# A change to a kernel

A Trainium2 kernel in raw Bass. Each change is traced through the code before it is run; then its result is given, and at the end why.

## The inputs

From the reference program:

~~~python
kernel_name = 'mk_gnn_resnorm_d4_gnn_r32_f0b73e'
~~~

The reference program's inputs, by name, type and shape:

~~~text
x: float32 [3125, 128]
src: int32 [100000]
dst: int32 [100000]
edge_attr_32: float32 [100000, 32]
edge_type_9: int32 [100000]
edge_weight: float32 [100000]
L0_gnn_W1: float32 [128, 128]
L0_gnn_b1: float32 [128]
L0_gnn_W2: float32 [128, 128]
L0_gnn_b2: float32 [128]
L1_gnn_Wq: float32 [128, 128]
L1_gnn_bq: float32 [128]
L1_gnn_Wk: float32 [128, 128]
L1_gnn_bk: float32 [128]
L1_gnn_Wv: float32 [128, 128]
L1_gnn_bv: float32 [128]
L1_gnn_We: float32 [32, 128]
L1_gnn_Wskip: float32 [128, 128]
L1_gnn_bskip: float32 [128]
L1_gnn_W1: float32 [128, 128]
L1_gnn_b1: float32 [128]
L1_gnn_W2: float32 [128, 128]
L1_gnn_b2: float32 [128]
L3_gnn_weights: float32 [3, 18, 128, 128]
L3_gnn_biases: float32 [3, 18, 128]
~~~

## The kernel

This version passes the check below. Parts that the changes do not touch are left out, as marked.

~~~python
from contextlib import ExitStack
import numpy as np
import concourse.bass as bass
from concourse import mybir
ALU = mybir.AluOpType
ACT = mybir.ActivationFunctionType
F32 = mybir.dt.float32
I32 = mybir.dt.int32
U16 = mybir.dt.uint16
BF16 = mybir.dt.bfloat16
AX = mybir.AxisListType
P = 128
D = 128
# ... lines 14 to 16 left out
ROWS = BLOCKS * P
# ... lines 18 to 24 left out
GROUP = 8
SLOTS = 64
RING = SLOTS // GROUP
# ... lines 28 to 30 left out
PAIR_BLOCKS = -(-PAIRS_PAD // P)
PAIR_COLS = PAIR_BLOCKS * P
HEADS = 4
HEAD = D // HEADS
EDGE_DIM = 32
# ... lines 36 to 42 left out
NODES = 5
WINDOWS = ROWS // NODES
CHUNK_W = 4
REGIONS = 4
SPLITS = -(-WINDOWS // CHUNK_W)
REGION = CHUNK_W * 2 * P
KEYS = NODES * BLOCKS
W_WAYS = 4
W_GROUPS = -(-(TILES + WINDOWS - 1) // GROUP)
# ... lines 52 to 60 left out
BANK = 512
# ... lines 62 to 72 left out
    def sb(self, name, shape, dt=F32):
        return self.stack.enter_context(self.nc.sbuf_tensor(name, shape, dt))
# ... lines 75 to 79 left out
    def __init__(self, eng, sem, start=0):
        self.eng, self.sem, self.start, self.n = eng, sem, start, 0
# ... lines 82 to 87 left out
def load_and_record(nc, S, dram, w):
    with ExitStack() as stack:
# ... lines 90 to 96 left out
        filled, loaded, placed = m.sem("filled"), m.sem("loaded"), m.sem("placed")
# ... lines 98 to 100 left out
        blank, raw_in, in_place, turned, kept = m.sem("w_blank"), m.sem("raw_in"), S["w_in_place"], m.sem("w_turned"), m.sem("w_kept")
# ... lines 102 to 144 left out
        def _(act):
# ... lines 146 to 164 left out
            for k, name in enumerate(("L1_gnn_bq", "L1_gnn_bk", "L1_gnn_bv", "L1_gnn_bskip", "L0_gnn_b2", "L1_gnn_b2")):
                act.dma_start(S["b_row"][:, k * D:(k + 1) * D],
                              w[name].rearrange("(a d) -> a d", a=1).to_broadcast([P, D])).then_inc(in_place, 16)
# ... lines 168 to 170 left out
            act.dma_start(dram["attr"][E:EDGES, :], S["zero"][0:EDGES - E, 0:EDGE_DIM]).then_inc(moved, 16)
# ... lines 172 to 176 left out
        def _(dve):
# ... lines 178 to 183 left out
            dve.memset(S["w_e"][:, :], 0.0).then_inc(blank, 1)
# ... lines 185 to 193 left out
            link(dve.tensor_copy(flag_f[:, :], S["ps"][0:1, 0:1]))
# ... lines 195 to 197 left out
            dve.tensor_copy(S["w_l0"][:, :], S["ps"][:, BANK:BANK + 2 * D]).then_inc(kept, 1)
            dve.wait_ge(kept, 1)
        @block.tensor
        def _(pe):
            pe.wait_ge(counted, 1)
            pe.wait_ge(placed, 4)
            pe.matmul(S["ps"][:, 0:1], S["ones"][:, :], nfall[:, :], start=True, stop=True).then_inc(summed, 1)
# ... lines 205 to 208 left out
def sort_by_key(nc, S, name, field, keys, shift):
    with ExitStack() as stack:
# ... lines 211 to 214 left out
        ones = m.sb(name + "_one", [P, TILES])
# ... lines 216 to 223 left out
        STEPS = 5
        block = stack.enter_context(nc.Block())
        @block.vector
        def _(dve):
# ... lines 228 to 237 left out
            with dve.Fori(0, keys) as i:
                step = Chain(dve, order, i * STEPS + done)
                step(dve.tensor_scalar(mask[:, :], key[:, :], k_now[:, 0:1], None, ALU.is_equal))
                dve.tensor_tensor_scan(rank[:, :], ones[:, :], mask[:, :], 0.0, ALU.mult, ALU.add).then_inc(ranked, 1)
                dve.wait_ge(prefixed, i + 1)
                step(dve.tensor_tensor(first[:, :], S["ps"][:, 0:1], total[:, :], ALU.add))
                step(dve.tensor_tensor(total[:, :], S["ps"][:, 1:2], total[:, :], ALU.add))
# ... lines 245 to 252 left out
        def _(pe):
            with pe.Fori(0, keys) as i:
# ... lines 255 to 257 left out
                pe.matmul(S["ps"][:, 1:2], S["ones"][:, :], last, start=True, stop=True).then_inc(prefixed, 1)
def scatter_records(nc, S, name, target, attr_from=None, attr_to=None):
    with ExitStack() as stack:
# ... lines 261 to 265 left out
        sent = [m.sem(f"{name}_sent{h}") for h in range(2)]
# ... lines 267 to 271 left out
        def _(pool):
            def one_round(i, again):
                for h in range(2):
                    if again:
                        pool.wait_ge(sent[h], i * per)
# ... lines 277 to 286 left out
                    for j in range(h * SCAT, (h + 1) * SCAT):
                        pool.indirect_dma_start(
                            out=target, out_offset=bass.IndirectOffsetOnAxis(ap=place[:, j:j + 1], axis=0),
                            in_=carry[:, j * REC:(j + 1) * REC], in_offset=None).then_inc(sent[h], 16)
                        if attr_from is not None:
                            pool.indirect_dma_start(
                                out=attr_to, out_offset=bass.IndirectOffsetOnAxis(ap=place[:, j:j + 1], axis=0),
                                in_=feats[:, j * EDGE_DIM:(j + 1) * EDGE_DIM], in_offset=None).then_inc(sent[h], 16)
# ... lines 295 to 297 left out
            for h in range(2):
                pool.wait_ge(sent[h], SCAT_ROUNDS * per)
        if attr_from is not None:
# ... lines 301 to 305 left out
            def _(sp):
                sp.wait_ge(aside, 16)
                whole = attr_from.rearrange("(p c) d -> p c d", p=P)
                def one_round(i, again):
                    for h in range(2):
                        if again:
                            sp.wait_ge(sent[h], i * per)
                        sp.dma_start(feats[:, h * SCAT * EDGE_DIM:(h + 1) * SCAT * EDGE_DIM].rearrange("p (c d) -> p c d", d=EDGE_DIM),
# ... lines 314 to 331 left out
class Stair:
    def __init__(self, m, S, name, per, pair_blocks, outputs, stored=False):
        self.name, self.per, self.blocks, self.outputs, self.stored = name, per, pair_blocks, outputs, stored
        self.windows = per != P
        self.cols = pair_blocks * P
# ... lines 337 to 339 left out
        self.nodes = m.sb(name + "_nodes", [P, self.cols]) if stored else None
        self.high_i = m.sb(name + "_highi", [P, self.cols], I32) if self.windows else None
        self.high = m.sb(name + "_high", [P, self.cols]) if self.windows else None
# ... lines 343 to 353 left out
        self.split = m.sb(name + "_split", [P, SPLIT_BLOCKS]) if self.windows else None
        self.columns = m.sb(name + "_columns", [P, self.steps_of])
        self.turned_columns = m.sb(name + "_rowsteps", [self.steps_of, P], I32)
def index_stage(nc, S, dram, tag, node_field, records, specs, send=None):
    with ExitStack() as stack:
        m = Memory(nc, stack)
# ... lines 360 to 365 stand in the diff
        got = [m.sem(f"{tag}_got{k}") for k in range(len(stairs))]
        order, built, turned, kept, filed, saved = (m.sem(tag + n) for n in (
            "_order", "_built", "_turned", "_kept", "_filed", "_saved"))
        outputs = [(s, array, what) for s in stairs for array, what in s.outputs]
        iotas = sum(4 if s.windows else 3 for s in stairs)
        block = stack.enter_context(nc.Block())
        def turn_of(n, cols):
            return S["ps"][:, (n % 2) * 4 * BANK:(n % 2) * 4 * BANK + cols]
# ... lines 374 to 395 left out
        def _(sp):
            for k, s in enumerate(stairs):
                sp.wait_ge(listed, k + 1)
                sp.dma_start(S[s.name + "_steps"][0:1, :].rearrange("o (c p) -> o c p", p=P), s.turned_columns[:, :]).then_inc(filed, 16)
            sent = 0
            for n, (s, array, what) in enumerate(outputs):
                if s.stored and what == "local":
                    sp.wait_ge(built, n + 1)
                    sp.dma_start(dram["loc"].rearrange("(b p) e -> p b e", p=P),
# ... lines 405 to 411 stand in the diff
        @block.vector
        def _(dve):
            link = Chain(dve, order)
            def climb_of(s, k):
                blocks = s.blocks
                if s.windows:
                    link(dve.tensor_scalar_mul(s.held[:, 0:SPLIT_BLOCKS], s.split[:, :], float(s.per)))
                    for c in range(SPLIT_BLOCKS):
                        link(dve.tensor_scalar(below[:, :], S["ps"][:, 0:TILES], s.held[:, c:c + 1], 0.0, ALU.is_lt, ALU.add,
                                               accum_out=s.count[:, blocks + c:blocks + c + 1]))
                link(dve.tensor_tensor(s.climb[:, :], s.climb[:, :], S["ps"][:, 0:TILES], ALU.add))
# ... lines 423 to 452 left out
            dve.wait_ge(spread, 1)
# ... lines 454 to 456 left out
            for k, s in enumerate(stairs):
                dve.wait_ge(flipped, k + 1)
                dve.tensor_copy(s.turned_columns[:, :], S["ps"][0:s.steps_of, (3 + 4 * k) * BANK:(3 + 4 * k) * BANK + P]).then_inc(listed, 1)
            n = 0
            for k, s in enumerate(stairs):
# ... lines 462 to 465 left out
                    link(dve.tensor_scalar(s.high_i[:, :], s.high_i[:, :], 7, None, ALU.arith_shift_right))
                    link(dve.tensor_copy(s.high[:, :], s.high_i[:, :]))
                    hv = s.high[:, :].rearrange("p (b e) -> p b e", e=P)
                spread_base = s.base[:, :].unsqueeze(2).to_broadcast([P, s.blocks, P])
                for array, what in s.outputs:
                    w = wide[:, n % 2, 0:s.cols].rearrange("p (b e) -> p b e", e=P)
# ... lines 472 to 478 stand in the diff
                        link(dve.tensor_copy(w, f[:, :, :, 0]))
                    elif what == "low":
                        link(dve.scalar_tensor_tensor(w, hv, -float(P), f[:, :, :, 0], ALU.mult, ALU.add))
                    elif what == "key":
                        link(dve.tensor_tensor(w, f[:, :, :, node_field], spread_base, ALU.subtract))
                        link(dve.scalar_tensor_tensor(w, w, float(BLOCKS), hv, ALU.mult, ALU.add))
                    elif what == "weight":
# ... lines 486 to 491 stand in the diff
        @block.tensor
        def _(pe):
            for lo in range(0, TILES, BANK):
                last = pe.matmul(S["ps"][:, lo:min(lo + BANK, TILES)], S["ones"][0:1, :], S["firsts"][0:1, lo:min(lo + BANK, TILES)],
                                 start=True, stop=True)
            last.then_inc(spread, 1)
            for k, s in enumerate(stairs):
                pe.wait_ge(stepped, k + 1)
                pe.transpose(S["ps"][0:s.steps_of, (3 + 4 * k) * BANK:(3 + 4 * k) * BANK + P], s.columns[:, :], S["ident"][:, :]).then_inc(flipped, 1)
            pe.wait_ge(listed, len(stairs))
            for n, (s, array, what) in enumerate(outputs):
                pe.wait_ge(built, n + 1)
                if n >= 2:
                    pe.wait_ge(kept, n - 1)
                for c in range(s.blocks):
                    last = pe.transpose(turn_of(n, s.cols)[:, c * P:(c + 1) * P], wide[:, n % 2, c * P:(c + 1) * P], S["ident"][:, :])
                last.then_inc(turned, 1)
        @block.scalar
        def _(act):
            for n, (s, array, what) in enumerate(outputs):
                act.wait_ge(turned, n + 1)
                act.activation(array[:, :], turn_of(n, s.cols), ACT.Copy).then_inc(kept, 1)
            act.wait_ge(kept, len(outputs))
def sort_by_block(nc, S, dram):
    DIGITS = ((0, 12, 4096.0), (32, 6, 64.0), (64, 0, 1.0))
    ROWS3 = 96
    PIECES = [(lo, min(lo + BANK, TILES)) for lo in range(0, TILES, BANK)]
    with ExitStack() as stack:
# ... lines 520 to 527 left out
        ones = m.sb("sb_ones", [ROWS3, TILES])
        column = m.sb("sb_column", [ROWS3, TILES])
        through = m.sb("sb_through", [ROWS3, TILES])
        first = m.sb("sb_first", [ROWS3, 1])
        before = m.sb("sb_before", [ROWS3, 1])
# ... lines 533 to 535 left out
        order, ready, marked, added, asked, told, split, spread, ranked, chose = (m.sem("sb_" + n) for n in (
            "order", "ready", "marked", "added", "asked", "told", "split", "spread", "ranked", "chose"))
        moved, fetched = m.sem("sb_moved"), m.sem("sb_fetched")
        rv = S["rec"][:, :].rearrange("p (c r) -> p c r", r=REC)
        ps = S["ps"]
        block = stack.enter_context(nc.Block())
        def rank(k):
            return ps[:, (2 + 2 * (k % 2)) * BANK:(2 + 2 * (k % 2)) * BANK + TILES]
        @block.vector
        def _(dve):
# ... lines 546 to 557 left out
            for lo, shift, value in DIGITS:
                dve.tensor_scalar_mul(digit_of[lo:lo + 32, :], S["ident"][lo:lo + 32, lo:lo + BLOCKS], value).then_inc(ready, 1)
                dve.memset(before[lo:lo + 32, :], float(EDGES * (lo // 32))).then_inc(ready, 1)
            dve.memset(ones[:, :], 1.0).then_inc(ready, 1)
            dve.wait_ge(ready, 9)
            dve.wait_ge(added, 1)
            link(dve.tensor_copy(column[:, :], ps[0:ROWS3, 0:TILES]))
            link(dve.tensor_tensor_scan(through[:, :], ones[:, :], column[:, :], 0.0, ALU.mult, ALU.add))
            dve.engine_nop().then_inc(asked, 1)
            dve.wait_ge(told, 1)
            link(dve.tensor_tensor(first[:, :], ps[0:ROWS3, 6 * BANK:6 * BANK + 1], before[:, :], ALU.subtract))
# ... lines 569 to 598 left out
        def _(act):
            act.wait_ge(ready, 8)
            act.activation(chosen[:, :, :], digit_of[:, :].unsqueeze(2).to_broadcast([ROWS3, BLOCKS, P]), ACT.Copy).then_inc(spread, 1)
        @block.tensor
        def _(pe):
# ... lines 604 to 608 left out
            last.then_inc(added, 1)
# ... lines 610 to 613 left out
            pe.wait_ge(spread, 1)
# ... lines 615 to 622 left out
def send_some(pool, S, dram, first, last):
    for c in range(first, last):
        pool.indirect_dma_start(out=dram["rec_by_src"], out_offset=bass.IndirectOffsetOnAxis(ap=S["pos"][:, c:c + 1], axis=0),
                                in_=S["rec"][:, c * REC:(c + 1) * REC], in_offset=None).then_inc(S["sent"], 16)
def send_records(pool, S, dram, stage):
    first, last = part_of(stage)
    send_some(pool, S, dram, first, last)
    if last == TILES:
        pool.wait_ge(S["sent"], 16 * TILES)
def link_nodes(nc, S, dram):
    WHOLE, REST = divmod(W_GROUPS, W_WAYS)
    MAIN = KEYS // 16 * 16
    with ExitStack() as stack:
# ... lines 636 to 642 left out
        paired, cleared, blank, marked = (m.sem("ln_" + n) for n in ("paired", "cleared", "blank", "marked"))
        heated = [m.sem(f"ln_heated{q}") for q in range(W_WAYS)]
        evicted, saved = ([m.sem(f"ln_{n}{r}") for r in range(REGIONS)] for n in ("evicted", "saved"))
        ps, steps = S["ps"], S["win_steps"]
        block = stack.enter_context(nc.Block())
        @block.gpsimd
        def _(pool):
# ... lines 650 to 652 left out
            for c in range(PAIR_BLOCKS):
                sent = first + 2 * c * part
# ... lines 655 to 665 left out
        def _(dve):
            dve.memset(zero[:, :], 0.0).then_inc(blank, 1)
            dve.memset(ps[:, :], 0.0).then_inc(blank, 1)
            def group(i, q):
                cols = bass.ds(i * (W_WAYS * GROUP) + q * GROUP, GROUP)
                dve.wait_ge(paired, i * W_WAYS + q + 1)
                dve.tensor_tensor(low[:, q, :, 0:P], S["col"][:, :].unsqueeze(1).to_broadcast([P, GROUP, P]),
                                  S["win_lo"][:, cols].unsqueeze(2).to_broadcast([P, GROUP, P]), ALU.is_equal).then_inc(marked, 1)
                dve.tensor_tensor(hot[:, q], S["col"][:, 0:KEYS].unsqueeze(1).to_broadcast([P, GROUP, KEYS]),
                                  S["win_key"][:, cols].unsqueeze(2).to_broadcast([P, GROUP, KEYS]), ALU.is_equal).then_inc(heated[q], 1)
                dve.wait_ge(marked, i * W_WAYS + q + 1)
                dve.tensor_tensor(low[:, q, :, P:2 * P], low[:, q, :, 0:P],
                                  S["win_w"][:, cols].unsqueeze(2).to_broadcast([P, GROUP, P]), ALU.mult).then_inc(heated[q], 1)
# ... lines 679 to 731 left out
def linked_sum(nc, S, dram, tag, which, weights=None, biases=None):
    WAYS = 4
    with ExitStack() as stack:
# ... lines 735 to 738 left out
        cleared, summed, copied, counted = (m.sem(f"{tag}_{n}") for n in ("cleared", "summed", "copied", "counted"))
        ps, half = S["ps"], ROWS // 2
# ... lines 741 to 801 left out
def gather_sum(nc, S, dram, tag, name, table, index, second=None):
    width, WAYS = D, 4
    GROUPS = -(-PAIRS // GROUP)
    TILE_GROUPS = -(-TILES // GROUP)
    WHOLE, REST = divmod(GROUPS, RING)
    back = second is not None
    shift = 0 if back else TILE_GROUPS % RING
    earlier = [0 if back else 16 * sum(min(GROUP, TILES - g * GROUP) for g in range(r, TILE_GROUPS, RING)) for r in range(RING)]
    got, landed = S["got"], S["landed"]
    with ExitStack() as stack:
        m = Memory(nc, stack)
        hot = m.sb(tag + "_hot", [P, WAYS, GROUP, P])
        summed, heated = ([m.sem(f"{tag}_{n}{q}") for q in range(WAYS)] for n in ("summed", "hot"))
        cleared, numbered = m.sem(tag + "_cleared"), m.sem(tag + "_numbered")
        loc, ps = S[name + "_loc"], S["ps"]
        iota = ps[:, 7 * BANK:7 * BANK + P]
        area = ps[:, 7 * BANK + P:7 * BANK + P + PIECE]
        if back:
            y = m.sb(tag + "_y", [P, 2, HW])
            product, biased = m.sem(tag + "_product"), m.sem(tag + "_biased")
            saved = [m.sem(f"{tag}_saved{k}") for k in range(2)]
            s = Stair(m, S, "src", P, PAIR_BLOCKS, None)
            firsts = m.sb("si_firsts", [1, TILES])
            wide = S["rec"][:, 0:2 * PAIR_COLS].rearrange("p (n c) -> p n c", n=2)
# ... lines 826 to 828 left out
            fetched, stored, carried, ready, climbing, tiled, got_rows, stepped, flipped, listed, order, packed, built, flat, placed, filed = (
# ... lines 830 to 1046 left out
        last = dve.bn_stats(S["stats"][:, b, :], t[:, b * D:(b + 1) * D])
# ... lines 1048 to 1050 left out
        last = dve.bn_aggr(S["moments"][:, b, :], S["stats"][:, b, :])
# ... lines 1052 to 1056 left out
        last = dve.tensor_scalar(out_of(b), t[:, b * D:(b + 1) * D], S["moments"][:, b, 0:1],
                                 S["rstd"][:, b:b + 1], ALU.subtract, ALU.mult)
# ... lines 1059 to 1061 left out
def mlp_layer(nc, S, dram, tag, first):
    with ExitStack() as stack:
# ... lines 1064 to 1074 left out
        averaged, turned, kept, hidden, active, product, biased, gelued, rooted, order, normed = (
            m.sem(f"{tag}_{n}") for n in ("averaged", "turned", "kept", "hidden", "active", "product", "biased",
                                          "gelued", "rooted", "order", "normed"))
        ps, half = S["ps"], CW // 2
# ... lines 1079 to 1161 left out
def mlp_and_linked_sum(nc, S, dram, weights, biases):
    WAYS, WIDE = 4, 4
    cuts = [0] + list(range(1, BLOCKS, WIDE)) + [BLOCKS]
    chunks = list(zip(cuts[:-1], cuts[1:]))
    with ExitStack() as stack:
        m = Memory(nc, stack)
        own = m.sb("f_links", [P, WAYS // 2, ROWS])
# ... lines 1169 to 1174 left out
        cleared, summed, turned, kept, hidden, active, product, biased, gelued, varied, rooted, order, normed = (
            m.sem("f_" + n) for n in ("cleared", "summed", "turned", "kept", "hidden", "active", "product", "biased",
                                      "gelued", "varied", "rooted", "order", "normed"))
        ps, half = S["ps"], ROWS // 2
# ... lines 1179 to 1188 left out
        def load(eng, b, lo, hi):
            if b < BLOCKS:
                if b >= WAYS:
                    eng.wait_ge(summed, b - WAYS + 1)
                eng.dma_start(links[b % WAYS][:, lo:hi], table[b * P:(b + 1) * P, lo:hi]).then_inc(landed[b % WAYS], 16)
        @block.sync
        def _(sp):
# ... lines 1196 to 1199 left out
            sp.dma_start(S["ms_b"][:, :], biases[last].rearrange("(a r) h -> a (r h)", a=1).to_broadcast([P, RW])).then_inc(S["ms_loaded"], 16)
# ... lines 1201 to 1205 left out
        def _(act):
            def keep(c):
                act.wait_ge(turned, c + 1)
                act.activation(agg_t[:, 0:width(c)], area(c), ACT.Copy).then_inc(kept, 1)
# ... lines 1210 to 1231 left out
        def _(pe):
# ... lines 1233 to 1238 left out
            def widen(c):
                pe.wait_ge(kept, c + 1)
                pe.matmul(area(c), w1, agg_t[:, 0:width(c)], start=True, stop=True).then_inc(hidden, 1)
            def narrow(c):
# ... lines 1243 to 1245 left out
                last.then_inc(product, 1)
# ... lines 1247 to 1256 left out
            pe.wait_ge(cleared, 1)
# ... lines 1258 to 1266 left out
        def _(dve):
            link = Chain(dve, order)
            dve.memset(ps[:, 0:BLOCKS * D], 0.0).then_inc(cleared, 1)
            dve.memset(var[:, :], 1.0).then_inc(cleared, 1)
            dve.wait_ge(cleared, 2)
            for c, (lo, hi) in enumerate(chunks):
                n, now = hi - lo, t[:, 0:width(c)]
                dve.wait_ge(product, c + 1)
                dve.tensor_tensor(now.rearrange("p (b d) -> p b d", d=D), area(c).rearrange("p (b d) -> p b d", d=D),
                                  b2.unsqueeze(1).to_broadcast([P, n, D]), ALU.add).then_inc(biased, 1)
# ... lines 1277 to 1294 left out
def project(nc, S, dram):
    with ExitStack() as stack:
# ... lines 1297 to 1299 left out
        turned, kept, product, split, drained = (m.sem("qkv_" + n) for n in ("turned", "kept", "product", "split", "drained"))
        saved = [m.sem(f"qkv_saved{k}") for k in range(2)]
        ps = S["ps"]
        outs = ps[:, 2 * BANK:(2 + CHUNK) * BANK].rearrange("p (b n) -> p b n", b=CHUNK)
# ... lines 1304 to 1308 left out
        def _(act):
            for c in range(CHUNKS):
                act.wait_ge(turned, c + 1)
                if c >= 2:
                    act.wait_ge(product, (c - 1) * CHUNK)
                act.activation(x_t[:, c % 2, :], ps[:, 0:CW], ACT.Copy).then_inc(kept, 1)
            act.wait_ge(kept, CHUNKS)
        @block.tensor
        def _(pe):
            def turn(c):
                if c:
                    pe.wait_ge(kept, c)
# ... lines 1321 to 1324 left out
            for c in range(CHUNKS):
                if c + 1 < CHUNKS:
                    turn(c + 1)
                else:
                    pe.wait_ge(kept, c + 1)
                for b in range(CHUNK):
                    if c:
                        pe.wait_ge(drained, (c - 1) * CHUNK + b + 1)
                    pe.matmul(outs[:, b, :], x_t[:, c % 2, b * D:(b + 1) * D], S["w_qkvs"][:, :], start=True, stop=True).then_inc(product, 1)
        @block.vector
        def _(dve):
            for c in range(CHUNKS):
                if c >= 2:
                    dve.wait_ge(saved[c % 2], (c // 2) * 16)
                for b in range(CHUNK):
                    at = (c * CHUNK + b) * D
                    dve.wait_ge(product, c * CHUNK + b + 1)
# ... lines 1342 to 1348 left out
        def _(sp):
            for c in range(CHUNKS):
                sp.wait_ge(split, c + 1)
                sp.dma_start(dram["kv"][c * (CHUNK * P):(c + 1) * (CHUNK * P), :].rearrange("(b p) d -> p b d", p=P),
                             kv[:, c % 2]).then_inc(saved[c % 2], 16)
            for k in range(2):
                sp.wait_ge(saved[k], 16 * ((CHUNKS + 1 - k) // 2))
def scores(nc, S, dram):
    STEP = P // EDGE_DIM
    WAYS = 6
    STEPS = -(-PAIRS // STEP)
    WHOLE, TAIL = divmod(STEPS, WAYS)
    with ExitStack() as stack:
        m = Memory(nc, stack)
        kv = m.sb("sc_kv", [P, WAYS, STEP, 2 * D])
# ... lines 1364 to 1370 stand in the diff
            [m.sem(f"sc_{n}{h}") for h in range(WAYS)] for n in ("landed", "featured", "placed", "turned",
            "kept", "heated", "product", "added", "multiplied", "scored", "saved"))
        spread = [m.sem(f"sc_spread{h}") for h in range(WAYS)]
        cleared = m.sem("sc_cleared")
        ps = S["ps"]
        block = stack.enter_context(nc.Block())
        def size(n):
# ... lines 1378 to 1393 stand in the diff
                i, q = divmod(n, WAYS)
                pool.wait_ge(added[q], i + 1)
                pool.nop(nofuse=True)
                for j in range(size(n)):
                    c = n * STEP + j
                    pool.indirect_dma_start(out=kv[:, q, j, :], out_offset=None, in_=dram["kv"],
                                            in_offset=bass.IndirectOffsetOnAxis(ap=S["d_src"][:, c:c + 1], axis=0)).then_inc(landed[q], 16)
        @block.sync
        def _(sp):
            for n in range(STEPS):
                i, q = divmod(n, WAYS)
                sp.wait_ge(turned[q], i + 1)
# ... lines 1406 to 1412 stand in the diff
                i, q = divmod(n, WAYS)
                act.wait_ge(turned[q], i + 2)
                before_last(act, product, q, i)
                act.activation(attr_t[:, q % 2, :], turn(q), ACT.Copy).then_inc(kept[q], 1)
            def store(n):
                i, q = divmod(n, WAYS)
                act.wait_ge(added[q], i + 2)
                act.dma_start(dram["ve"][n], kve[:, q, 1, :]).then_inc(saved[q], 16)
            turn_out(0)
            for n in range(STEPS):
                if n + 1 < STEPS:
                    turn_out(n + 1)
                store(n)
            for q in range(WAYS):
# ... lines 1427 to 1434 stand in the diff
            def heat(i, q):
                dve.wait_ge(spread[q], i + 2)
                dve.wait_ge(product[q], i + 1)
                dve.tensor_scalar(hot_t[:, q, :], spread_loc(q), S["part"][:, 0:1], None, ALU.is_equal).then_inc(heated[q], 1)
            def score(i, q, saves, pairs=STEP):
                dve.wait_ge(landed[q], i * (16 * STEP) + 16 * pairs)
                dve.wait_ge(product[q], i + 2)
# ... lines 1442 to 1448 stand in the diff
                                  kve[:, q, 0, :].rearrange("p (k d) -> p k d", d=D), ALU.mult).then_inc(multiplied[q], 1)
                dve.wait_ge(multiplied[q], i + 1)
                dve.tensor_reduce(S["alpha"][:, :, bass.ds(i * (WAYS * STEP) + q * STEP, STEP)].rearrange("p a k -> p k a"),
                                  prod[:, q % 2, :].rearrange("p (k a c) -> p k a c", a=HEADS, c=HEAD), AX.X, ALU.add).then_inc(scored[q], 1)
            def round_of(i, saves):
                heat(i, 0)
                heat(i, 1)
                for q in range(WAYS):
                    if q + 2 < WAYS:
                        heat(i, q + 2)
                    score(i, q, saves)
# ... lines 1460 to 1468 stand in the diff
        @block.tensor
        def _(pe):
            for q in range(WAYS):
                pe.sem_inc(turned[q], 1)
                pe.sem_inc(product[q], 1)
# ... lines 1474 to 1488 stand in the diff
                for j in range(STEP):
# ... lines 1490 to 1496 stand in the diff
                for q in range(WAYS):
                    step(i, q)
                    if q + 2 < WAYS:
                        spread_row(i, q + 2)
                    else:
                        spread_row(i + 1, q + 2 - WAYS)
            for q in range(TAIL):
                step(WHOLE, q)
                if q + 2 < TAIL:
                    spread_row(WHOLE, q + 2)
def softmax_maxima(nc, S, dram):
    L = PAIRS_PAD
    HR = HEADS * PAIR_BLOCKS
    with ExitStack() as stack:
# ... lines 1511 to 1515 left out
        loc = m.sb("mx_loc", [P, L])
# ... lines 1517 to 1520 left out
        open_b, open_a, open_s = (m.sb("mx_open" + n, [P, L]) for n in ("before", "after", "same"))
# ... lines 1522 to 1528 left out
        turned, kept, stored, loaded, order, asked, told, ready, exped, shared, done = (m.sem("mx_" + n) for n in (
            "turned", "kept", "stored", "loaded", "order", "asked", "told", "ready", "exped", "shared", "done"))
        fronted, noded = m.sem("mx_fronted"), m.sem("mx_noded")
        divided, refilled = ([m.sem(f"mx_{n}{h}") for h in range(HEADS)] for n in ("divided", "refilled"))
        ps = S["ps"]
# ... lines 1534 to 1536 left out
        flat_loc = dram["loc"].rearrange("b e -> (b e)")
        @block.tensor
        def _(pe):
            for n in range(HR):
                h, c = divmod(n, PAIR_BLOCKS)
                if n >= 4:
                    pe.wait_ge(kept, n - 3)
                pe.transpose(ps[:, (n % 4) * BANK:(n % 4) * BANK + P], S["alpha"][:, h, c * P:(c + 1) * P], S["ident"][:, :]).then_inc(turned, 1)
            for way in range(4):
                pe.wait_ge(asked, 2 * way + 1)
                pe.transpose(ps[0:HEADS, 4 * BANK:4 * BANK + P], ends[:, 0:HEADS], S["ident"][:, :])
                pe.transpose(ps[0:HEADS, 4 * BANK + P:4 * BANK + 2 * P], ends[:, HEADS:2 * HEADS], S["ident"][:, :]).then_inc(told, 1)
                pe.wait_ge(asked, 2 * way + 2)
                src = cross[:, 0:P] if way % 2 == 0 else cross[:, 1:P + 1]
                pe.transpose(ps[:, 5 * BANK:5 * BANK + HEADS], src, S["ident"][0:HEADS, 0:HEADS]).then_inc(told, 1)
            for n in range(HR):
# ... lines 1553 to 1557 left out
                pe.transpose(ps[:, (n % 4) * BANK:(n % 4) * BANK + P], turn[:, n, :], S["ident"][:, :]).then_inc(turned, 1)
# ... lines 1559 to 1562 left out
        def _(act):
            for n in range(HR):
                act.wait_ge(turned, n + 1)
                act.activation(turn[:, n, :], ps[:, (n % 4) * BANK:(n % 4) * BANK + P], ACT.Copy,
                               scale=float(HEAD) ** -0.5).then_inc(kept, 1)
# ... lines 1568 to 1570 left out
            for n in range(HR):
                h, c = divmod(n, PAIR_BLOCKS)
                act.wait_ge(turned, HR + n + 1)
                act.activation(S["alpha"][:, h, c * P:(c + 1) * P], ps[:, (n % 4) * BANK:(n % 4) * BANK + P], ACT.Copy).then_inc(done, 1)
            act.wait_ge(done, HR)
        @block.sync
        def _(sp):
# ... lines 1578 to 1580 left out
            for t, a in ((node_b, dram["node"][0:P * L]), (node, dram["node"][1:1 + P * L]),
                         (node_a, dram["node"][2:2 + P * L]), (loc, flat_loc[0:P * L])):
                sp.dma_start(t[:, :], a.rearrange("(p c) -> p c", p=P)).then_inc(noded, 16)
            for h in range(HEADS):
                sp.wait_ge(kept, (h + 1) * PAIR_BLOCKS)
# ... lines 1586 to 1665 left out
def weigh_values(nc, S, dram):
    WAYS, FACED = 6, 3
    OWN = GROUP - FACED
    GROUPS = -(-PAIRS // GROUP)
    WHOLE, REST = divmod(GROUPS, WAYS)
    with ExitStack() as stack:
# ... lines 1672 to 1674 left out
        landed, summed, heated, weighed = ([m.sem(f"wv_{n}{q}") for q in range(WAYS)] for n in ("landed", "summed", "hot", "weighed"))
        away = m.sb("wv_away", [P, 2, FACED, P])
        cleared, numbered, added, apart = (m.sem("wv_" + n) for n in ("cleared", "numbered", "added", "apart"))
        faced = [m.sem(f"wv_faced{q}") for q in range(WAYS)]
        ps = S["ps"]
# ... lines 1680 to 1708 left out
        def _(dve):
# ... lines 1710 to 1712 left out
            def group(i, q):
                cols = bass.ds(start_of(i, q), GROUP)
# ... lines 1715 to 1749 left out
def residual_norm(nc, S, dram, tag, light, out=None):
    with ExitStack() as stack:
# ... lines 1752 to 1756 left out
        varied, rooted, order, normed, saved = (m.sem(f"{tag}_{n}") for n in ("varied", "rooted", "order", "normed", "saved"))
# ... lines 1758 to 1786 left out
        if out is not None:
            @block.sync
            def _(sp):
                whole, cut = (BLOCKS - 1) * P, BLOCKS // 2
                for lo, hi in ((0, cut), (cut, BLOCKS - 1)):
                    sp.wait_ge(normed, hi)
                    sp.dma_start(out[lo * P:hi * P, :].rearrange("(b p) d -> p b d", p=P),
                                 S["x"][:, lo * D:hi * D].rearrange("p (b d) -> p b d", d=D)).then_inc(saved, 16)
                sp.wait_ge(normed, BLOCKS)
                sp.dma_start(out[whole:N, :], S["x"][0:N - whole, (BLOCKS - 1) * D:]).then_inc(saved, 16)
                sp.wait_ge(saved, 48)
def norm_and_messages(nc, S, dram):
    AREAS = 4
    LISTED_AT, FLAT_AT = 3, 5
    with ExitStack() as stack:
        m = Memory(nc, stack)
        y = m.sb("ms_y", [P, 3, HW])
        wide = m.sb("ms_wide", [P, PAIR_COLS])
        tile_rows = m.sb("ms_tiles", [P, PAIR_BLOCKS, P * REC])
        full, rest = divmod(TILES, P)
        turned, kept, product, biased = (m.sem("ms_" + n) for n in ("turned", "kept", "product", "biased"))
        saved = [m.sem(f"ms_saved{k}") for k in range(3)]
        carried, packed, built, flat, placed = (m.sem("ms_" + k) for k in ("carried", "packed", "built", "flat", "placed"))
# ... lines 1810 to 1813 left out
        ps = S["ps"]
# ... lines 1815 to 1819 left out
        def keep_rows(eng, b):
            eng.wait_ge(biased, (b + 1) * PIECES)
            eng.dma_start(dram["y_forward"][b * P:(b + 1) * P, :], y[:, b % 3, :]).then_inc(saved[b % 3], 16)
        @block.sync
        def _(sp):
# ... lines 1825 to 1828 left out
            for k in range(3):
                sp.wait_ge(saved[k], 16 * ((BLOCKS + 2 - k) // 3))
# ... lines 1831 to 1834 left out
        def _(act):
            def keep(c):
                act.wait_ge(turned, c + 1)
                act.activation(S["x_t"][:, c * CW:(c + 1) * CW], ps[:, 0:CW], ACT.Copy).then_inc(kept, 1)
# ... lines 1839 to 1844 left out
            for b in range(BLOCKS):
# ... lines 1846 to 1849 left out
                if b == FLAT_AT:
                    act.wait_ge(flat, 1)
                    act.activation(S["d_msg"][:, :], flattening, ACT.Copy).then_inc(placed, 1)
                if b % 2:
                    keep_rows(act, b)
            act.wait_ge(placed, 1)
        @block.tensor
        def _(pe):
            def turn(c):
                pe.wait_ge(normed, (c + 1) * CHUNK)
                if c:
                    pe.wait_ge(kept, c)
# ... lines 1862 to 1864 left out
            def flatten():
                pe.wait_ge(built, 1)
                for lo in range(0, TILES, P):
                    tall = min(P, TILES - lo)
                    last = pe.transpose(flattening[:, lo:lo + tall], wide[0:tall, lo:lo + P], S["ident"][0:tall, 0:tall])
# ... lines 1870 to 1872 left out
            for b in range(BLOCKS):
                if b % CHUNK == 0:
                    pe.wait_ge(kept, b // CHUNK + 1)
                for k in range(PIECES):
# ... lines 1877 to 1879 left out
                    pe.matmul(area(n), S["x_t"][:, b * D:(b + 1) * D], S["ms_w"][:, k * PIECE:(k + 1) * PIECE],
                              start=True, stop=True).then_inc(product, 1)
# ... lines 1882 to 1886 left out
        def _(dve):
            def list_rows():
                t = tile_rows[:, :, :].rearrange("p b (e r) -> p b e r", r=REC)
                w = wide[:, :].rearrange("p (b e) -> p b e", e=P)
# ... lines 1891 to 1899 left out
            def front(c):
                part = slice(c * CHUNK, (c + 1) * CHUNK)
# ... lines 1902 to 1909 left out
            def back(c):
                part = slice(c * CHUNK, (c + 1) * CHUNK)
# ... lines 1912 to 1921 left out
            for b in range(BLOCKS):
# ... lines 1923 to 1926 left out
                if b >= 3:
                    dve.wait_ge(saved[b % 3], 16 * (b // 3))
                for k in range(PIECES):
                    n = b * PIECES + k
                    dve.wait_ge(product, n + 1)
# ... lines 1932 to 1936 left out
            dve.wait_ge(normed, BLOCKS)
            dve.wait_ge(built, 1)
def gnn_kernel(nc, ins, out):
    def scratch(name, shape, dt=F32):
        return nc.dram_tensor(name, shape, dt, kind="Internal").ap()
    dram = {
# ... lines 1943 to 1949 stand in the diff
    }
    Memory.spent = []
    with ExitStack() as stack:
        m = Memory(nc, stack)
        S = {
            "ident": m.sb("ident", [P, P]), "strict": m.sb("strict", [P, P]), "ones": m.sb("ones", [P, P]),
            "col": m.sb("col", [P, P]), "part": m.sb("part", [P, 1]), "flag": m.sb("flag_i", [1, 1], I32),
            "x": m.sb("x_rows", [P, BLOCKS * D]),
            "dst_loc": m.sb("dst_loc", [P, PAIR_COLS]), "d_src": m.sb("d_src", [P, PAIR_COLS], I32),
            "dst_steps": m.sb("dst_steps", [1, 3 * PAIR_COLS], I32),
            "w_l0": m.sb("w_l0", [P, 2 * D]), "w_qkvs": m.sb("w_qkvs", [P, 4 * D]), "w_l1": m.sb("w_l1", [P, 2, D]),
            "w_e": m.sb("w_e", [P, 4 * D]), "b_col": m.sb("b_col", [P, 2]), "b_row": m.sb("b_row", [P, 6 * D]),
            "rec": m.sb("rec", [P, TILES * REC]), "pos": m.sb("pos", [P, TILES], I32),
            "sent": nc.alloc_semaphore("records_sent"),
            "ps": stack.enter_context(nc.psum_tensor("ps", [P, 8 * BANK], F32)),
        }
        with ExitStack() as first:
# ... lines 1967 to 1969 left out
            S["zero"] = f.sb("zero", [P, EDGE_DIM])
            load_and_record(nc, S, dram, ins)
            unsorted = nc.values_load(S["flag"][0:1, 0:1], min_val=0, max_val=EDGES)
            with nc.If(unsorted > 0):
                for eng in (nc.gpsimd, nc.scalar, nc.tensor, nc.vector, nc.sync):
                    eng.nop(nofuse=True)
# ... lines 1976 to 1994 left out
        with ExitStack() as layer:
            a = Memory(nc, layer)
            S["alpha"] = a.sb("alpha_cols", [P, HEADS, PAIR_COLS])
# ... lines 1998 to 2005 left out
        with ExitStack() as last:
            r = Memory(nc, last)
            S["src_loc"] = r.sb("src_loc", [P, PAIR_COLS])
            S["d_msg"], S["s_msg"] = (r.sb(n, [P, TILES], I32) for n in ("d_msg", "s_msg"))
            S["src_steps"] = r.sb("src_steps", [1, 3 * PAIR_COLS], I32)
# ... lines 2011 to 2038 left out
~~~

## The check

Each version is built for the chip and then run in the instruction-level simulator with its race detector on. The run must end, and the outputs must be finite and agree with the reference within bounds. A version can fail by a data race, a semaphore race, a deadlock, NaN or inf, wrong values, a read of memory that it has not written, or a refusal by the build. The simulator fills memory that was never written with NaN and refuses most reads of bytes that still belong to an earlier tile.

## Change 1, to the kernel above

~~~diff
--- before.py
+++ after.py
@@ -360,6 +360,7 @@
         stairs = [Stair(m, S, *spec) for spec in specs]
         widest = max(s.cols for s in stairs)
         wide = m.sb(tag + "_wide", [P, 2, widest])
+        two = m.sb(tag + "_two", [P, PAIR_COLS], BF16)
         below = m.sb(tag + "_below", [P, TILES])
         ready, spread, tiled, stepped, flipped, listed = (m.sem(tag + n) for n in (
             "_iota", "_spread", "_tiled", "_stepped", "_flipped", "_listed"))
@@ -405,7 +406,8 @@
                                  wide[:, n % 2, 0:s.cols].rearrange("p (b e) -> p b e", e=P)).then_inc(saved, 16)
                     sp.dma_start(dram["node"][1:1 + PAIR_COLS * P].rearrange("(b p e) -> p b e", p=P, e=P),
                                  s.nodes[:, :].rearrange("p (b e) -> p b e", e=P)).then_inc(saved, 16)
-                    sent += 2
+                    sp.dma_start(dram["loc_two"].rearrange("(b p) e -> p b e", p=P), two[:, :].rearrange("p (b e) -> p b e", e=P)).then_inc(saved, 16)
+                    sent += 3
             sp.wait_ge(filed, 16 * len(stairs))
             if sent:
                 sp.wait_ge(saved, 16 * sent)
@@ -472,7 +474,7 @@
                     if n >= 2:
                         dve.wait_ge(turned, n - 1)
                         if s.stored and n - 2 == sum(len(t.outputs) for t in stairs[:k]):
-                            dve.wait_ge(saved, 32)
+                            dve.wait_ge(saved, 48)
                     if what == "local":
                         link(dve.tensor_tensor(w, f[:, :, :, node_field], spread_base, ALU.subtract))
                     elif what == "source":
@@ -486,6 +488,7 @@
                         link(dve.tensor_copy(w, f[:, :, :, 3]))
                     if what == "local" and s.stored:
                         link(dve.tensor_copy(s.nodes[:, :].rearrange("p (b e) -> p b e", e=P), f[:, :, :, node_field]))
+                        link(dve.tensor_copy(two[:, :], wide[:, n % 2, 0:s.cols]))
                     dve.engine_nop().then_inc(built, 1)
                     n += 1
             dve.wait_ge(listed, len(stairs))
@@ -1364,7 +1367,8 @@
         kve = m.sb("sc_kve", [P, WAYS, 2, STEP * D])
         attr = m.sb("sc_attr", [P, WAYS, STEP * EDGE_DIM])
         attr_t = m.sb("sc_attrT", [P, 2, P])
-        locr = m.sb("sc_locr", [1, WAYS, STEP * P])
+        locr = m.sb("sc_locr", [1, WAYS, STEP * P], BF16)
+        one_row = m.sb("sc_ones", [1, P], BF16)
         hot_t = m.sb("sc_hotT", [P, WAYS, STEP * P])
         prod = m.sb("sc_prod", [P, 2, STEP * D])
         landed, featured, placed, turned, kept, heated, product, added, multiplied, scored, saved = (
@@ -1378,16 +1382,17 @@
             return min(STEP, PAIRS - n * STEP)
         def times(q):
             return WHOLE + (q < TAIL)
+        by_pair = ps[:, 0:STEP * BANK].rearrange("p (k c) -> p k c", c=BANK)[:, :, 0:D]
         def qe(q):
-            return ps[:, (q % 2) * 2 * BANK:(q % 2) * 2 * BANK + STEP * D]
-        def feat(q):
-            return ps[:, (q % 2) * 2 * BANK + BANK:(q % 2) * 2 * BANK + BANK + STEP * D]
+            return ps[:, (4 + q % 2) * BANK:(4 + q % 2) * BANK + STEP * D]
         def turn(q):
-            return ps[:, (4 + q % 2) * BANK:(4 + q % 2) * BANK + P]
+            return ps[:, 7 * BANK:7 * BANK + P]
         def spread_loc(q):
-            return ps[:, (6 + q % 2) * BANK:(6 + q % 2) * BANK + STEP * P]
+            return ps[:, 6 * BANK:6 * BANK + STEP * P]
         def before_last(eng, sems, q, i):
             eng.wait_ge(sems[(q - 2) % WAYS], i + 1 + (q >= 2))
+        def before(eng, sems, q, i):
+            eng.wait_ge(sems[(q - 1) % WAYS], i + 1 + (q >= 1))
         @block.gpsimd
         def _(pool):
             for n in range(WHOLE * WAYS + TAIL):
@@ -1406,7 +1411,7 @@
                 sp.dma_start(attr[:, q, :].rearrange("p (k d) -> p k d", d=EDGE_DIM),
                              dram["attr_pairs"][n * STEP:(n + 1) * STEP, :, :].rearrange("k e d -> e k d")).then_inc(featured[q], 16)
                 sp.wait_ge(spread[q], i + 1)
-                sp.dma_start(locr[0:1, q, :], dram["loc"][n * STEP:(n + 1) * STEP, :].rearrange("(a k) e -> a (k e)", a=1)).then_inc(placed[q], 16)
+                sp.dma_start(locr[0:1, q, :], dram["loc_two"][n * STEP:(n + 1) * STEP, :].rearrange("(a k) e -> a (k e)", a=1)).then_inc(placed[q], 16)
         @block.scalar
         def _(act):
             def turn_out(n):
@@ -1427,8 +1432,9 @@
                 act.wait_ge(saved[q], 16 * times(q))
         @block.vector
         def _(dve):
+            dve.memset(one_row[:, :], 1.0).then_inc(cleared, 1)
             dve.memset(S["alpha"][:, :, :], 0.0).then_inc(cleared, 1)
-            dve.wait_ge(cleared, 1)
+            dve.wait_ge(cleared, 2)
             for q in range(WAYS):
                 for s in (heated, added, scored, kept):
                     dve.sem_inc(s[q], 1)
@@ -1442,7 +1448,7 @@
                 if saves is not None:
                     dve.wait_ge(saved[q], saves * 16)
                 dve.tensor_tensor(kve[:, q].rearrange("p a (k d) -> p k a d", d=D), kv[:, q].rearrange("p k (a d) -> p k a d", a=2),
-                                  feat(q).rearrange("p (k d) -> p k d", d=D).unsqueeze(2).to_broadcast([P, STEP, 2, D]),
+                                  by_pair.unsqueeze(2).to_broadcast([P, STEP, 2, D]),
                                   ALU.add).then_inc(added[q], 1)
                 dve.wait_ge(added[q], i + 2)
                 dve.tensor_tensor(prod[:, q % 2, :].rearrange("p (k d) -> p k d", d=D), qe(q).rearrange("p (k d) -> p k d", d=D),
@@ -1460,9 +1466,11 @@
             round_of(0, None)
             with dve.Fori(1, WHOLE) as i:
                 round_of(i, i)
-            for q in range(TAIL):
+            for q in range(min(2, TAIL)):
                 heat(WHOLE, q)
             for q in range(TAIL):
+                if q + 2 < TAIL:
+                    heat(WHOLE, q + 2)
                 score(WHOLE, q, WHOLE, size(WHOLE * WAYS + q))
             for q in range(WAYS):
                 dve.wait_ge(scored[q], times(q) + 1)
@@ -1474,15 +1482,15 @@
                 pe.sem_inc(spread[q], 1)
             def spread_row(i, q):
                 pe.wait_ge(placed[q], (i + 1) * 16)
-                before_last(pe, heated, q, i)
-                pe.matmul(spread_loc(q), S["ones"][0:1, :], locr[0:1, q, :], start=True, stop=True).then_inc(spread[q], 1)
+                before(pe, heated, q, i)
+                pe.matmul(spread_loc(q), one_row[:, :], locr[0:1, q, :], start=True, stop=True).then_inc(spread[q], 1)
             def step(i, q):
                 start = i * (WAYS * STEP) + q * STEP
                 _, cols = nc.values_load_multi_w_load_instructions(
                     S["dst_steps"][0:1, bass.ds(start + PAIR_COLS, STEP)], engines=[mybir.EngineType.PE], min_val=0,
                     max_val=(BLOCKS - 1) * D, skip_runtime_bounds_check_because="block numbers are counts of blocks")
                 pe.wait_ge(featured[q], (i + 1) * 16)
-                before_last(pe, kept, q, i)
+                before(pe, kept, q, i)
                 pe.transpose(turn(q), attr[:, q, :], S["ident"][:, :]).then_inc(turned[q], 1)
                 before_last(pe, scored, q, i)
                 pe.wait_ge(heated[q], i + 2)
@@ -1490,7 +1498,12 @@
                     pe.matmul(qe(q)[:, j * D:(j + 1) * D], hot_t[:, q, j * P:(j + 1) * P],
                               S["q"][:, bass.ds(cols[j], D)], start=True, stop=True)
                 pe.wait_ge(kept[q], i + 2)
-                pe.matmul(feat(q), attr_t[:, q % 2, :], S["w_e"][:, :], start=True, stop=True).then_inc(product[q], 1)
+                before(pe, added, q, i)
+                for j in range(STEP):
+                    own = slice(j * EDGE_DIM, (j + 1) * EDGE_DIM)
+                    last = pe.matmul(by_pair[:, j, :], attr_t[own, q % 2, :], S["w_e"][own, j * D:(j + 1) * D], start=True, stop=True)
+                last.then_inc(product[q], 1)
+            pe.wait_ge(cleared, 2)
             for q in range(2):
                 spread_row(0, q)
             with pe.Fori(0, WHOLE) as i:
@@ -1943,7 +1956,7 @@
         "rec_by_dst": scratch("rec_by_dst", [EDGES, REC]), "rec_by_src": scratch("rec_by_src", [EDGES, REC]),
         "attr": scratch("attr", [EDGES, EDGE_DIM]), "attr_given": scratch("attr_given", [EDGES, EDGE_DIM]),
         "attr_pairs": scratch("attr_pairs", [PAIR_COLS, P, EDGE_DIM]),
-        "linked": scratch("linked", [2, WINDOWS, KEYS, P]), "loc": scratch("loc", [PAIR_COLS, P]),
+        "linked": scratch("linked", [2, WINDOWS, KEYS, P]), "loc": scratch("loc", [PAIR_COLS, P]), "loc_two": scratch("loc_two", [PAIR_COLS, P], BF16),
         "node": scratch("node", [PAIR_COLS * P + P]), "src_firsts": scratch("src_firsts", [TILES]), "kv": scratch("kv", [ROWS, 2 * D]),
         "ve": scratch("ve", [PAIRS_PAD // 4, P, 4 * D]), "alpha": scratch("alpha", [HEADS, PAIR_COLS, P]),
         "y_forward": scratch("y_forward", [ROWS, HW]), "y_back": scratch("y_back", [ROWS, HW]),
~~~

### Trace

1. Hunks in order.
 - `index_stage`: allocates `two`, [128, PAIR_COLS] BF16, once per tag.
 - Its sync queue: a third DMA `two` -> `dram["loc_two"]`, +16 on `saved`; `sent += 3`.
 - Its DVE: `wait_ge(saved, 32)` becomes 48; a linked cast copy `wide` -> `two` before the `built` nop.
 - `scores` buffers: `locr` becomes BF16, `one_row` [1,128] BF16 is new.
 - PSUM map: `by_pair` banks 0-3 (128 columns each), `qe` banks 4/5, `spread_loc` bank 6, `turn` bank 7; new helper `before` (previous way).
 - Sync reads `loc_two`; DVE memsets `one_row`, `cleared` goes to 2.
 - The add reads `by_pair`; tail heats are interleaved with scores.
 - PE: `spread_row`, the transpose and the feature matmuls wait on the previous way; one K=128 matmul becomes four K=32 ones; PE waits on `cleared` at 2.
 - `loc_two` is added to DRAM.

2. Who writes `two`, and is it complete? `link(dve.tensor_copy(two[:, :], wide[:, n % 2, 0:s.cols]))` needs s.cols = PAIR_COLS. The neighbouring store of `wide[..., 0:s.cols]` fills `loc`, which has PAIR_COLS rows, and the node store has PAIR_COLS*P elements, so the stored stair has that width. The source `w` was written by a linked subtract two instructions earlier. The Chain body is left out; its use on dependent pairs throughout, such as `high_i` then `high`, shows that it waits. The `built` nop follows, and sync waits `built` at n+1 before all three DMAs.

3. Count of `saved`. Three DMAs give 48. The DVE wait before reuse of that `wide` slot is now 48, the total, so partial completions of several DMAs cannot satisfy it. The final wait is 16*3. A stage without a stored stair leaves `two` unused and `sent` at 0. The `loc_two` bytes are therefore landed before `index_stage` ends and `scores` reads them.

4. Does BF16 spoil the block test? `loc` is an integer difference compared with partition numbers 0..127. Integers of magnitude up to 256 are exact in BF16. A larger one rounds to a magnitude of at least 256 with its sign kept, so no outsider becomes 0..127. The K=1 product with 1.0 lands in fp32 PSUM exactly. Both matmul operands are BF16, and the sync load is BF16 to BF16 with no cast, as HWDGE requires.

5. `one_row` before its first read: DVE memsets it, +1 on `cleared`, then alpha, +1. PE waits for `cleared` at 2 before the first `spread_row`. Two is the total of the printed increments, so both must have completed.

6. Bank 6, now single. PE: `spread_row(0,0)` waits heated[5] >= 1, met by the starting increment. `spread_row(0,1)` waits heated[0] >= 2, which is heat(0,0). DVE's heat(0,0) needs spread[0] >= 2 and product[0] >= 1, both already provided. Then heat(0,1) follows spread 1. `spread_row(0,2)` comes after step(0,0) and waits heated[1] >= 2. Each write thus follows the preceding read; the order holds in both directions because heat q waits spread[q].

7. Round end. After step(0,4), `spread_row(1,0)` waits heated[5] >= 2: heat(0,5) precedes score(0,3) on DVE and needs spread 5, issued after step(0,3). After step(0,5), `spread_row(1,1)` waits heated[0] >= 3, which is heat(1,0) after score(0,5). Score(0,5) needs product[5] >= 2 from step(0,5), already issued. No cycle there.

8. Bank 7, single. step waits kept[q-1]: for (0,0) kept[5] >= 1, the starting value; for (0,1) kept[0] >= 2, ACT's copy of step 0; for (1,0) kept[5] >= 2. ACT reads only after turned[q] >= i+2. PE and ACT alternate on the bank.

9. Banks 0-3, single. The feature matmuls wait added[q-1]. For (0,0), added[5] >= 1 is the starting value. For (0,1), added[0] >= 2 is the add in score(0,0). Could this hang? DVE runs heat(0,2) before score(0,0); heat(0,2) needs spread 2, issued before step(0,1). For (0,2), score(0,1) stands behind heat(0,3), whose spread was issued after step(0,1). For (1,0), added[5] >= 2 is score(0,5), fed by product[5]. Every dependency points at an earlier PE instruction.

10. ACT in that loop: `turn_out(n+1)` precedes `store(n)`. step(n+1) transposes before its `added` wait, so turn_out(n+1) can finish; store(n) then waits added(n), already fed by step n. turn_out(n+2) behind it needs turned(n+2) and product(n), both reachable. The pool's gather for a slot waits its own earlier add, which that chain satisfies.

11. Tail. Heats first do ways 0 and 1, then heat q+2 before score q, matching PE's step q then spread q+2. With TAIL = 4, spread 2 waits heated[1], step 1 waits added[0], and score 0 sits after heat 2, whose spread 2 already ran. The old order (all heats first) would have put heat 3 before score 0 while spread 3 is behind step 1; that is the cycle the reordering avoids. The loop's last trip prefetches tail ways 0 and 1, with no new need for `placed`.

12. `qe` parity. Banks 4 and 5; step waits scored[q-2] before writing, and the product read in score completes before its reduction. WAYS is even, so parity survives the round change. The PE writes bank 4 while DVE reads 5, never the same one.

13. The four matmuls. attr_t and w_e slices start at the same partition 32j, K=32, output [128,128] inside bank j. Different row tiles in one bank would collide, as the Trainium skill's PSUM page states; here each j has its own bank. The tensor-engine page allows row starts 0/32/64/96, and says matmuls end in program order, so `last.then_inc(product)` covers all four. A builder limit on start 96 is not shown.

14. Same values? The old single matmul produced pair k's features from a w_e that is zeroed first (`dve.memset(S["w_e"][:, :], 0.0)`) and must be block diagonal for that product to have been right; the placing lines are left out. Diagonal block j is rows 32j.., columns 128j.., as sliced.

15. The add's operand: `by_pair` [P,4,128], broadcast to [P,4,2,128], stride 512; kv is SBUF, so only one PSUM input. Reading several PSUM banks in one instruction is stated as possible on TRN2. All 512 elements were written by this step.

16. Space: `two` adds 2*PAIR_COLS bytes beside `wide` at 8 bytes a column; the total cannot be formed. In `scores`, `locr` shrinks by 6*512*2 bytes and `one_row` adds 256.

17. Weighing: no fault found. The riskiest access is the single-buffered `by_pair` rewrite, closed by `before(pe, added, q, i)`; the tail deadlock is closed by the interleaved heat. What remains is an unseen space total or a builder rule on partition 96. The forecast is a pass.

Verdict before the run: it passes the check (chance of passing: 75 in 100).

### Result

The version passed the check. It also gave the right result on a Trainium2 chip.

## Why change 1 passed

A near version failed with a data race:

~~~text
PsumBankConflict: PSUM bank conflict (core 0): DVE READ(ps) and the earlier PE WRITE(ps) both use PSUM bank 0, partitions 0-31, and nothing orders them: the earlier instruction is PE instruction #2406 and engine DVE is only synchronized with PE instructions through #2404.
Prior Instruction I-10166 :  PE Matmult out=[dt.float32@ps_set+128:[[4096, 128], [1, 128]]] in=[dt.float32@q_set:R[PE_tmp_10164][[3200, 128], [1, 128]], dt.float32@sc_hotT_set+512:[[3072, 128], [1, 128]]] start_tensor_calc=True stop_tensor_calc=True tile_size=(128, 128) tile_position=(0, 0) 
[cut]
~~~

From that version to this one (the hunks that bear on the fault; 2 others are left out):

~~~diff
--- before.py
+++ after.py
@@ -1383,15 +1383,15 @@
         def times(q):
             return WHOLE + (q < TAIL)
-        by_pair = ps[:, 0:STEP * BANK].rearrange("p (k c) -> p k c", c=BANK)
+        by_pair = ps[:, 0:STEP * BANK].rearrange("p (k c) -> p k c", c=BANK)[:, :, 0:D]
         def qe(q):
-            return by_pair[:, :, (q % 2) * D:(q % 2 + 1) * D]
-        def feat(q):
-            return by_pair[:, :, (2 + q % 2) * D:(3 + q % 2) * D]
+            return ps[:, (4 + q % 2) * BANK:(4 + q % 2) * BANK + STEP * D]
         def turn(q):
-            return ps[:, (4 + q % 2) * BANK:(4 + q % 2) * BANK + P]
+            return ps[:, 7 * BANK:7 * BANK + P]
         def spread_loc(q):
-            return ps[:, (6 + q % 2) * BANK:(6 + q % 2) * BANK + STEP * P]
+            return ps[:, 6 * BANK:6 * BANK + STEP * P]
         def before_last(eng, sems, q, i):
             eng.wait_ge(sems[(q - 2) % WAYS], i + 1 + (q >= 2))
+        def before(eng, sems, q, i):
+            eng.wait_ge(sems[(q - 1) % WAYS], i + 1 + (q >= 1))
         @block.gpsimd
         def _(pool):
@@ -1449,8 +1449,8 @@
                     dve.wait_ge(saved[q], saves * 16)
                 dve.tensor_tensor(kve[:, q].rearrange("p a (k d) -> p k a d", d=D), kv[:, q].rearrange("p k (a d) -> p k a d", a=2),
-                                  feat(q).unsqueeze(2).to_broadcast([P, STEP, 2, D]),
+                                  by_pair.unsqueeze(2).to_broadcast([P, STEP, 2, D]),
                                   ALU.add).then_inc(added[q], 1)
                 dve.wait_ge(added[q], i + 2)
-                dve.tensor_tensor(prod[:, q % 2, :].rearrange("p (k d) -> p k d", d=D), qe(q),
+                dve.tensor_tensor(prod[:, q % 2, :].rearrange("p (k d) -> p k d", d=D), qe(q).rearrange("p (k d) -> p k d", d=D),
                                   kve[:, q, 0, :].rearrange("p (k d) -> p k d", d=D), ALU.mult).then_inc(multiplied[q], 1)
                 dve.wait_ge(multiplied[q], i + 1)
@@ -1481,5 +1483,5 @@
             def spread_row(i, q):
                 pe.wait_ge(placed[q], (i + 1) * 16)
-                before_last(pe, heated, q, i)
+                before(pe, heated, q, i)
                 pe.matmul(spread_loc(q), one_row[:, :], locr[0:1, q, :], start=True, stop=True).then_inc(spread[q], 1)
             def step(i, q):
~~~

The easiest place to break is the PSUM area `by_pair`. The four feature matmuls, issued with no wait or explicit drain between them, must sit in four banks, one per K=32 row slice, because the PSUM page says TensorE writes from different row tiles may not share a bank and quadrant at once. The area spans banks 0 to 3 and exists once, so DVE's add of the previous way reads the very banks that PE writes next. `before(pe, added, q, i)` makes PE wait for that add. The product no longer lives there: `qe(q)` has bank 4 or 5, guarded by `before_last(pe, scored, q, i)`.

In the near version `qe` and `feat` of both parities were column slices of the same four banks. Its waits followed the way two back, so while DVE read one parity, PE wrote the other parity's columns. The message shows this: DVE READ and PE WRITE on bank 0, the PE instruction a `Matmult` with `q_set` and `sc_hotT_set` as inputs, so a `qe` matmul. Its `ps_set+128` is the column slice of odd parity. The DVE reader is not named; likely the add or the multiply of the previous way. Disjoint columns do not help: the page's rule, and the message, go by bank and partitions.

The trace in hindsight. The forecast was right. Steps 9 and 12 decided it: single `by_pair` closed by the `added` wait, and `qe` alone in banks 4 and 5. Step 13 gave the row-tile reason for four banks.

Step 12's "the PE writes bank 4 while DVE reads 5, never the same one" holds at any one time, and it rests on the wait on `scored[q-2]` that the step names: PE writes bank 4 again two ways later, and `before_last(pe, scored, q, i)` orders that write after DVE's read.

Step 14 rested on left-out lines for the block-diagonal `w_e`, and step 2 on the stored stair's width; the run's correct values support both. The pass settles the space total and the builder's acceptance of a start at partition 96; the chip's right result agrees.

To carry over. When PSUM areas are regrouped so that several buffers or parities share banks, check each PE write against the other engine's last read of the same bank and quadrant, not the same columns, and recount which earlier way each wait must name.
